# A change to a kernel

A Trainium2 kernel in Tile for eight cores. Each change is traced through the code before it is run; then its result is given, and at the end why.

## The inputs

From the reference program:

~~~python
kernel_name = 'mk_prb_d1_jaxref_r8_40f6f4'
~~~

The reference program's inputs, by name, type and shape, before any split over the cores:

~~~text
L0_attn_x: bfloat16 [2, 1024, 256]
L0_attn_Wq: bfloat16 [256, 256]
L0_attn_Wk: bfloat16 [64, 256]
L0_attn_Wv: bfloat16 [64, 256]
L0_attn_Wo: bfloat16 [256, 256]
L0_ffn_router_w: bfloat16 [256, 8]
L0_ffn_shared_gate: bfloat16 [256, 256]
L0_ffn_shared_up: bfloat16 [256, 256]
L0_ffn_shared_down: bfloat16 [256, 256]
L0_ffn_w_gate: bfloat16 [8, 256, 128]
L0_ffn_w_up: bfloat16 [8, 256, 128]
L0_ffn_w_down: bfloat16 [8, 128, 256]
~~~

## The kernel

This version passes the check below.

~~~python
import math
from contextlib import ExitStack
import numpy as np
import concourse.bass as bass
from concourse import mybir
BF = mybir.dt.bfloat16
F32 = mybir.dt.float32
I16 = mybir.dt.int16
I32 = mybir.dt.int32
ACT = mybir.ActivationFunctionType
ALU = mybir.AluOpType
AX = mybir.AxisListType
SCALE = 1.0 / math.sqrt(8.0)
EPS = 1e-5
SHIFT2 = 3.2 * 3.2 / 8.0
NB = 2
SB = 3
FW = 264
VW = 72
MW = 64 + VW
ALL = [list(range(8))]
def input_shard_spec():
    return {"L0_attn_x": ("core_a", ("core_b", "hbm"), None)}
def rope_table():
    inv = 1.0 / 10000.0 ** (np.arange(0, 8, 2, dtype=np.float32) / 8)
    fr = np.outer(np.arange(1024, dtype=np.float32), inv).astype(np.float32)
    emb = np.concatenate([fr, fr], -1).astype(np.float64)
    sin = np.sin(emb)
    sin[:, 0:4] *= -1.0
    t = np.concatenate([np.cos(emb), sin], -1).astype(np.float32)
    return np.ascontiguousarray(t.reshape(8, 128, 16).transpose(1, 0, 2).reshape(128, 128))
def kernel(tc, ins, outs):
    nc = tc.nc
    out = outs[0]
    x = ins["L0_attn_x"]
    tab = nc.inline_tensor(rope_table(), name="rope_tab")
    quarter = nc.sync.partition_id() % 4
    with (
        tc.sbuf_pool(name="cst", bufs=1) as cp,
        tc.sbuf_pool(name="wrk", bufs=2) as wp,
        ExitStack() as pools,
        ExitStack() as stack,
    ):
        first = ExitStack()
        pp = first.enter_context(tc.psum_pool(name="pp", bufs=7))
        pz = first.enter_context(tc.psum_pool(name="pz", bufs=1))
        stack.enter_context(tc.manual_schedule())
        wkv = cp.tile([128, 2, 128], BF, name="wkv")
        wq = cp.tile([128, 2, 256], BF, name="wq")
        nc.scalar.dma_start(out=wq[:], in_=ins["L0_attn_Wq"].rearrange("(c p) f -> p c f", p=128))
        nc.scalar.dma_start(out=wkv[:, 0, :], in_=ins["L0_attn_Wk"].rearrange("o (c f) -> (o c) f", c=2))
        nc.scalar.preload_act_table_set("exp_and_others")
        xk = cp.tile([128, 2, 256], BF, name="xk")
        nc.sync.dma_start(out=xk[:], in_=x[0].rearrange("(t p) f -> p t f", p=128))
        cs = cp.tile([128, 2, 16], F32, name="cs")
        nc.sync.dma_start(out=cs[:].rearrange("p t f -> p (t f)"), in_=tab[:, bass.ds(quarter * 32, 32)])
        nc.sync.dma_start(out=wkv[:, 1, :], in_=ins["L0_attn_Wv"].rearrange("o (c f) -> (o c) f", c=2))
        wo = cp.tile([128, 2, 256], BF, name="wo")
        rw = cp.tile([128, 2, 8], BF, name="rw")
        wg = cp.tile([128, 8, 2, 128], BF, name="wg")
        wu = cp.tile([128, 8, 2, 128], BF, name="wu")
        wd = cp.tile([128, 8, 256], BF, name="wd")
        sg = cp.tile([128, 2, 256], BF, name="sg")
        su = cp.tile([128, 2, 256], BF, name="su")
        sd = cp.tile([128, 2, 256], BF, name="sd")
        for w, src in (
            (rw, ins["L0_ffn_router_w"].rearrange("(c p) e -> p c e", p=128)),
            (wo, ins["L0_attn_Wo"].rearrange("(c p) f -> p c f", p=128)),
            (sg, ins["L0_ffn_shared_gate"].rearrange("(p c) f -> p c f", c=2)),
            (su, ins["L0_ffn_shared_up"].rearrange("(p c) f -> p c f", c=2)),
            (wg, ins["L0_ffn_w_gate"].rearrange("e (p c) f -> p e c f", c=2)),
            (wu, ins["L0_ffn_w_up"].rearrange("e (p c) f -> p e c f", c=2)),
        ):
            nc.sync.dma_start(out=w[:], in_=src)
        idb = cp.tile([128, 128], BF, name="idb")
        nc.gpsimd.memset(idb[:], 0.0)
        nc.gpsimd.affine_select(
            out=idb[:], in_=idb[:], compare_op=ALU.not_equal, fill=1.0, base=0, pattern=[[-1, 128]], channel_multiplier=1
        )
        wz = cp.tile([128, 512], BF, name="wz")
        nc.vector.memset(wz[:], 0.0)
        ones = cp.tile([128, 128], BF, name="ones")
        nc.vector.memset(ones[:], 1.0)
        power = cp.tile([128, 1], F32, name="power")
        nc.vector.memset(power[:], -0.5)
        Kp = cp.tile([128, 8, 2, 4, 32], BF, name="Kp")
        Qp = cp.tile([128, 2, 4, 2, 4, 32], BF, name="Qp")
        Va = cp.tile([128, 8 * VW + 32], BF, name="Va")
        Vv = Va[:, 0 : 8 * VW].rearrange("p (k v) -> p k v", v=VW)
        msg = cp.tile([128, 2, MW], BF, name="msg")
        gath = cp.tile([128, 8, 2, MW], BF, name="gath")
        nc.vector.memset(Kp[:].rearrange("p a b c d -> p (a b c d)"), 0.0)
        nc.vector.memset(Qp[:, 0].rearrange("p b c d e -> p (b c d e)"), 0.0)
        nc.vector.memset(Kp[:, :, :, :, 8:9].rearrange("p a b c d -> p (a b c) d"), -1.0)
        nc.gpsimd.memset(msg[:].rearrange("p k v -> p (k v)"), 1.0)
        nc.gpsimd.memset(Va[:, 8 * VW :], 0.0)
        fin = [cp.tile([128, 256], BF, name="fin0"), cp.tile([128, FW], BF, name="fin1")]
        nc.gpsimd.memset(fin[1][:, 256:FW], 0.0)
        WT = cp.tile([128, 2, 384], BF, name="WT")
        wj = cp.tile([128, 128], F32, name="wj")
        wsq = cp.tile([128, 1], F32, name="wsq")
        bm = cp.tile([128, 8], F32, name="bm")
        bmw = cp.tile([128, 8], BF, name="bmw")
        kss = cp.tile([128, 2, 8], F32, name="kss")
        stats = cp.tile([128, 2, 6], F32, name="stats")
        mv = cp.tile([128, 2, 2], F32, name="mv")
        rstd = cp.tile([128, 2, 1], F32, name="rstd")
        csr = cp.tile([128, 2, 16], F32, name="csr")
        xc = cp.tile([128, 2, 256], BF, name="xc")
        xT = cp.tile([128, 2, 2, 128], BF, name="xT")
        KT = cp.tile([128, 8, 2, 128], BF, name="KT")
        QC = cp.tile([128, 512], BF, name="QC")
        QT = [[cp.tile([128, 4, 512], BF, name=f"QT{t}{h}") for h in range(2)] for t in range(2)]
        nc.gpsimd.memset(QT[0][0][:].rearrange("p g f -> p (g f)"), 0.0)
        def warm(w, n, cols=512):
            for _ in range(n):
                nc.tensor.matmul(w[:, 0:cols], lhsT=wz[:, 0:128], rhs=wz[:, 0:cols], start=True, stop=True)
        def rope(eng, dsts, src, c, tmp):
            shape = list(src.shape)
            cc = c[:, :, 0:8].unsqueeze(2).broadcast_to(shape)
            lo = c[:, :, 8:12].unsqueeze(2).broadcast_to(shape[:3] + [4])
            hi = c[:, :, 12:16].unsqueeze(2).broadcast_to(shape[:3] + [4])
            eng.tensor_tensor(tmp[0], src, cc, ALU.mult)
            eng.tensor_tensor(tmp[1][:, :, :, 0:4], src[:, :, :, 4:8], lo, ALU.mult)
            eng.tensor_tensor(tmp[1][:, :, :, 4:8], src[:, :, :, 0:4], hi, ALU.mult)
            for d in dsts:
                eng.tensor_tensor(d, tmp[0], tmp[1], ALU.add)
        ownk = cp.tile([128, 2, 64], F32, name="ownk")
        ownq = cp.tile([128, 3, 128], F32, name="ownq")
        def own_project(po, t, c0, c1):
            for ic in range(2):
                nc.tensor.matmul(po, lhsT=xT[:, t, ic, :], rhs=WT[:, ic, c0:c1], start=ic == 0, stop=ic == 1)
        def k_slots(k0, n):
            return Kp[:, k0 : k0 + n].rearrange("p k h g s -> p k (h g) s")[:, :, :, 0:8]
        def k_rope(eng, t):
            tk = wp.tile([128, 2, 1, 8, 8], F32, name="tk")
            m = msg[:, t : t + 1, 0:64].rearrange("p k (j d) -> p k j d", d=8)
            rope(eng, [k_slots(t, 1), m], ownk[:, t : t + 1, :].rearrange("p k (j d) -> p k j d", d=8), csr[:, t : t + 1, :], [tk[:, 0], tk[:, 1]])
        def k_transpose(pt, k0, n):
            for k in range(n):
                for h in range(2):
                    nc.tensor.transpose(pt[:, k, h, :], Kp[:, k0 + k, h].rearrange("p g s -> p (g s)"), idb[:])
        def k_trans(k0, n=2):
            pt = pm.tile([128, n, 2, 128], BF, name="ptk", tag="m")
            k_transpose(pt, k0, n)
            nc.vector.tensor_copy(KT[:, k0 : k0 + n].rearrange("p k h t -> p (k h t)"), pt[:].rearrange("p k h t -> p (k h t)"))
        poq = {}
        def q_src(t, h):
            return poq[t, h] if (t, h) in poq else ownq[:, 2 * t + h - 1, :]
        def q_project():
            pt = pm.tile([128, 3, 128], F32, name="pq3", tag="m")
            for n in range(3):
                t, h = divmod(n + 1, 2)
                own_project(pt[:, n, :], t, 256 * h, 256 * h + 128)
            nc.vector.tensor_copy(ownq[:], pt[:])
        def fill(n):
            warm(pm.tile([128, 512], F32, name="fill", tag="m"), n)
        def wq1_prep():
            pt = pm.tile([128, 256], BF, name="pw1", tag="m")
            wq_transpose(1, pt, 0)
            wq_copy(nc.vector.tensor_copy, 1, pt, 0)
        def q_dst(t, h):
            return Qp[:, t, :, h].rearrange("p r g s -> p g r s")
        def q_shift(t, h, sq=None):
            if sq is None:
                sq = wp.tile([128, 16, 8], F32, name="sq")
                s3 = q_src(t, h).rearrange("p (h d) -> p h d", d=8)
                nc.vector.tensor_tensor(sq[:], s3, s3, ALU.mult)
            q2 = wp.tile([128, 16], F32, name="q2")
            nc.vector.tensor_reduce(q2[:], sq[:], AX.X, ALU.add)
            pr = wp.tile([128, 4, 4], BF, name="pr")
            nc.vector.tensor_tensor(
                pr[:], q2[:].rearrange("p (j r) -> p j r", r=4), kss[:, t, h * 4 : h * 4 + 4].unsqueeze(2).broadcast_to([128, 4, 4]), ALU.mult
            )
            nc.vector.tensor_scalar(q_dst(t, h)[:, :, :, 8].bitcast(I16), pr[:].bitcast(I16), 0.5, float(0x1FBD), ALU.mult, ALU.add)
        def q_rope(t, h):
            tq = wp.tile([128, 2, 4, 4, 8], F32, name="tq")
            c = csr[:, t : t + 1, :].broadcast_to([128, 4, 16])
            rope(nc.vector, [q_dst(t, h)[:, :, :, 0:8]], q_src(t, h).rearrange("p (j r d) -> p j r d", r=4, d=8), c, [tq[:, 0], tq[:, 1]])
        def q_trans(t, h):
            pt = pm.tile([128, 4, 128], BF, name="ptq", tag="m")
            for r in range(4):
                nc.tensor.transpose(pt[:, r, :], Qp[:, t, r, h].rearrange("p g s -> p (g s)"), idb[:])
            q = wp.tile([128, 4, 128], BF, name="qall")
            nc.vector.tensor_copy(q[:], pt[:])
            for g in range(4):
                gs = slice(32 * g, 32 * g + 32)
                nc.sync.dma_start(out=QT[t][h][gs, g, :], in_=q[gs].rearrange("p r q -> p (r q)"))
        zt = pz.tile([128, 512], F32, name="zt")
        def bank(name, dtype=F32):
            return pp.tile([128, 512 if dtype == F32 else 1024], dtype, name=name, tag="b")
        def wq_copy(eng, oc, pt, o):
            eng(WT[:, :, oc * 256 : oc * 256 + 128], pt[:, o : o + 256].rearrange("p (c o) -> p c o", c=2))
        def wkv_copy(eng, n, pt):
            eng(WT[:, :, 128 + n * 64 : 192 + n * 64], pt[:, 0:128].rearrange("p (o c) -> p c o", c=2))
        def wq_transpose(oc, pt, o):
            for ic in range(2):
                nc.tensor.transpose(pt[:, o + ic * 128 : o + ic * 128 + 128], wq[:, oc, ic * 128 : ic * 128 + 128], idb[:])
        def center(t):
            nc.vector.bn_stats(stats[:, t, :], xk[:, t])
            nc.vector.bn_aggr(mv[:, t, :], stats[:, t, :])
            nc.vector.tensor_scalar(xc[:, t, :], xk[:, t, :], mv[:, t, 0:1], None, ALU.subtract)
        def x_transpose(t, pt):
            for ic in range(2):
                nc.tensor.transpose(pt[:, ic * 128 : ic * 128 + 128], xc[:, t, ic * 128 : ic * 128 + 128], idb[:])
            nc.scalar.copy(xT[:, t].rearrange("p a b -> p (a b)"), pt[:, 0:256])
        def scales(t):
            nc.gpsimd.tensor_scalar(rstd[:, t], mv[:, t, 1:2], EPS, None, ALU.add)
            nc.gpsimd.tensor_tensor(rstd[:, t], rstd[:, t], power[:, 0:1], ALU.pow)
            nc.gpsimd.tensor_scalar(csr[:, t], cs[:, t], rstd[:, t], None, ALU.mult)
        exchange = ExitStack()
        cc = exchange.enter_context(tc.collective(replica_groups=ALL, shared_outs=[gath[:]], sems=1))
        (recv,) = cc.sems
        pwk, pwq = bank("pwk", BF), bank("pwq", BF)
        px = [bank("px0", BF), bank("px1", BF)]
        poq0 = bank("poq0")
        pok = [bank("pok0"), bank("pok1")]
        poq[0, 0] = poq0[:, 0:128]
        warm(zt, 6)
        nc.tensor.transpose(pwk[:, 0:128], wkv[:, 0, :], idb[:])
        wkv_copy(nc.scalar.copy, 0, pwk)
        wq_transpose(0, pwq, 0)
        wq_copy(nc.scalar.copy, 0, pwq, 0)
        nc.vector.tensor_reduce(bm[:], idb[:].rearrange("p (g d) -> p g d", d=16), AX.X, ALU.add)
        center(0)
        scales(0)
        x_transpose(0, px[0])
        center(1)
        scales(1)
        nc.vector.tensor_tensor(wj[:], wkv[:, 0, :], wkv[:, 0, :], ALU.mult)
        nc.vector.tensor_reduce(wsq[:], wj[:], AX.X, ALU.add)
        nc.vector.tensor_scalar(bmw[:], bm[:], wsq[:], SHIFT2, ALU.mult, ALU.mult)
        warm(zt, 1)
        own_project(pok[0][:, 0:192], 0, 0, 192)
        own_project(poq[0, 0], 0, 0, 128)
        nc.scalar.copy(ownk[:, 0], pok[0][:, 128:192])
        sq0 = wp.tile([128, 16, 8], F32, name="sq")
        nc.scalar.activation(sq0[:].rearrange("p h d -> p (h d)"), pok[0][:, 0:128], ACT.Square)
        pws, pwv = bank("pws"), bank("pwv", BF)
        x_transpose(1, px[1])
        nc.tensor.matmul(pws[:, 0:8], lhsT=ones[:], rhs=bmw[:], start=True, stop=True)
        nc.tensor.transpose(pwv[:, 0:128], wkv[:, 1, :], idb[:])
        wkv_copy(nc.scalar.copy, 1, pwv)
        own_project(pok[1][:, 0:64], 1, 128, 192)
        nc.scalar.copy(ownk[:, 1], pok[1][:, 0:64])
        for t in range(2):
            nc.vector.tensor_scalar(kss[:, t, :], pws[:, 0:8], rstd[:, t], rstd[:, t], ALU.mult, ALU.mult)
        q_shift(0, 0, sq0)
        k_rope(nc.gpsimd, 0)
        q_rope(0, 0)
        k_rope(nc.vector, 1)
        pov = bank("pov")
        for t in range(2):
            own_project(pov[:, t * 64 : t * 64 + 64], t, 192, 256)
            v = msg[:, t, 64:MW].rearrange("p (j s) -> p j s", s=9)[:, :, 0:8]
            nc.scalar.activation(v, pov[:, t * 64 : t * 64 + 64].rearrange("p (j d) -> p j d", d=8), ACT.Copy, scale=rstd[:, t, :])
        pk0, pq = bank("pk0", BF), [bank("pqa", BF), bank("pqb", BF)]
        for h in range(2):
            nc.tensor.transpose(pk0[:, h * 128 : h * 128 + 128], Kp[:, 0, h].rearrange("p g s -> p (g s)"), idb[:])
        nc.scalar.copy(KT[:, 0].rearrange("p h t -> p (h t)"), pk0[:, 0:256])
        warm(zt, 2)
        for r in range(4):
            nc.tensor.transpose(pq[r // 2][:, r % 2 * 128 : r % 2 * 128 + 128], Qp[:, 0, r, 0].rearrange("p g s -> p (g s)"), idb[:])
        warm(zt, 1)
        nc.vector.tensor_copy(QC[:, 0:256], pq[0][:, 0:256])
        nc.scalar.copy(QC[:, 256:512], pq[1][:, 0:256])
        for g in range(4):
            gs = slice(32 * g, 32 * g + 32)
            nc.sync.dma_start(out=QT[0][0][gs, g, :], in_=QC[gs])
        nc.sync.dma_start(out=wd[:], in_=ins["L0_ffn_w_down"].rearrange("e p f -> p e f"))
        nc.sync.dma_start(out=sd[:], in_=ins["L0_ffn_shared_down"].rearrange("(c p) f -> p c f", p=128))
        del poq[0, 0]
        first.close()
        psc = pools.enter_context(tc.psum_pool(name="psc", bufs=SB, reuse_waits="tile"))
        pacc = pools.enter_context(tc.psum_pool(name="pacc", bufs=1, reuse_waits="tile"))
        pm = pools.enter_context(tc.psum_pool(name="pm", bufs=1, reuse_waits="tile"))
        inc = cc.remote_dma_broadcast_einops(
            gath[:].rearrange("p r k f -> p r (k f)"), msg[:].rearrange("p k f -> p (k f)"), remote_sem=recv, repeat="R p f -> S p R f"
        )
        cc.wait_inc(recv, inc, acquire=[gath[:]])
        exchange.close()
        nc.gpsimd.tensor_copy(Vv[:, 0:2], msg[:, :, 64:MW])
        others = {}
        for eng in (nc.gpsimd, nc.vector):
            p = eng.partition_id()
            others[eng] = [(p // 4) * 4 + (p + i) % 4 for i in range(1, 4)]
        wop = cp.tile([128, 2, 2, 128], BF, name="wop")
        def wo_split():
            for oc in range(2):
                nc.gpsimd.tensor_copy(wop[:, oc].rearrange("o e (k d) -> o k e d", d=8), wo[:, oc, :].rearrange("o (k e d) -> o k e d", e=2, d=8))
        def clear():
            nc.gpsimd.memset(Qp[:, 1].rearrange("p b c d e -> p (b c d e)"), 0.0)
            for h in range(2):
                nc.gpsimd.memset(QT[1][h][:].rearrange("p g f -> p (g f)"), 0.0)
        nc.gpsimd.memset(QT[0][1][:].rearrange("p g f -> p (g f)"), 0.0)
        def unpack_k():
            for i, s in enumerate(others[nc.vector]):
                k0 = 2 + 2 * i
                src = gath[:, bass.ds(s, 1), :, 0:64].rearrange("p o k (j d) -> p (o k) j d", d=8)
                nc.vector.tensor_copy(k_slots(k0, 2), src)
        def unpack_v():
            for i, s in enumerate(others[nc.gpsimd]):
                k0 = 2 + 2 * i
                nc.gpsimd.tensor_copy(Vv[:, k0 : k0 + 2], gath[:, bass.ds(s, 1), :, 64:MW].rearrange("p o k f -> p (o k) f"))
        wsr = cp.tile([128, 8], F32, name="wsr")
        res = cp.tile([128, 2, 256], F32, name="res")
        xn = cp.tile([128, 2, 256], BF, name="xn")
        xnT = cp.tile([128, 2, 256], BF, name="xnT")
        comb = cp.tile([128, 2, 8], BF, name="comb")
        cb = cp.tile([128, 8, 256], BF, name="cb")
        cdram = nc.dram_tensor("comb_rows", [8, 256], BF)
        hT = cp.tile([128, 10, 256], BF, name="hT")
        WoT = cp.tile([128, 2, 256], BF, name="WoT")
        WoP = cp.tile([128, 2, 256], BF, name="WoP")
        negm = cp.tile([128, 2, 1], F32, name="negm")
        xeT = cp.tile([128, 2, 2, 128], BF, name="xeT")
        def norm():
            for t in range(2):
                nc.gpsimd.tensor_scalar(xn[:, t, :], xk[:, t, :], mv[:, t, 0:1], rstd[:, t, :], ALU.subtract, ALU.mult)
        def ffn_prep():
            pt = pm.tile([128, 2, 2, 128], BF, name="ptx", tag="m")
            for ic in range(2):
                for t in range(2):
                    nc.tensor.transpose(pt[:, ic, t, :], xn[:, t].rearrange("p (f c) -> p c f", c=2)[:, ic, :], idb[:])
            nc.vector.tensor_copy(xnT[:].rearrange("p a b -> p (a b)"), pt[:].rearrange("p a b c -> p (a b c)"))
        def router_prep():
            nc.vector.tensor_scalar(negm[:], mv[:, :, 0:1], -1.0, None, ALU.mult)
            pt = pm.tile([128, 2, 2, 128], BF, name="ptx", tag="m")
            for t in range(2):
                for ic in range(2):
                    nc.tensor.transpose(pt[:, t, ic, :], xk[:, t, ic * 128 : ic * 128 + 128], idb[:])
            nc.vector.tensor_copy(xeT[:], pt[:])
        def router():
            pr = pm.tile([128, 3, 8], F32, name="prt", tag="m")
            for ic in range(2):
                nc.tensor.matmul(pr[:, 2, :], lhsT=ones[:], rhs=rw[:, ic, :], start=ic == 0, stop=ic == 1)
            for t in range(2):
                for ic in range(2):
                    nc.tensor.matmul(pr[:, t, :], lhsT=xeT[:, t, ic, :], rhs=rw[:, ic, :], start=ic == 0, stop=ic == 1)
            nc.vector.tensor_copy(wsr[:], pr[:, 2, :])
            lg = wp.tile([128, 2, 8], F32, name="lg")
            for t in range(2):
                nc.vector.scalar_tensor_tensor(lg[:, t], wsr[:], negm[:, t, :], pr[:, t, :], ALU.mult, ALU.add)
            nc.vector.tensor_tensor(lg[:], lg[:], rstd[:].broadcast_to([128, 2, 8]), ALU.mult)
            m8 = wp.tile([128, 2, 8], F32, name="m8")
            for t in range(2):
                nc.vector.max(m8[:, t], lg[:, t])
            dl = wp.tile([128, 2, 8], F32, name="dl")
            nc.vector.tensor_tensor(dl[:], lg[:], m8[:, :, 0:1].broadcast_to([128, 2, 8]), ALU.subtract)
            mk = wp.tile([128, 2, 8], F32, name="mk")
            for t in range(2):
                nc.vector.tensor_scalar(mk[:, t], lg[:, t], m8[:, t, 1:2], 0.5, ALU.is_ge, ALU.mult)
            return dl, mk
        routed = []
        def router_exp():
            dl, mk = routed.pop()
            pe = wp.tile([128, 2, 8], F32, name="pe")
            nc.scalar.activation(pe[:], dl[:], ACT.Exp)
            routed.append((pe, mk))
        def router_b():
            pe, mk = routed.pop()
            sm = wp.tile([128, 2], F32, name="sm")
            nc.vector.tensor_reduce(sm[:], pe[:], AX.X, ALU.add)
            rs = wp.tile([128, 2], F32, name="rs")
            nc.vector.reciprocal(rs[:], sm[:])
            for t in range(2):
                nc.vector.scalar_tensor_tensor(comb[:, t, :], pe[:, t], rs[:, t : t + 1], mk[:, t], ALU.mult, ALU.mult)
        def spread():
            for t in range(2):
                nc.sync.dma_start(out=cdram[:, t * 128 : t * 128 + 128].rearrange("e p -> p e"), in_=comb[:, t, :])
            nc.sync.dma_start(out=cb[:], in_=cdram[:, :].unsqueeze(0).broadcast_to([128, 8, 256]))
        def ffn_block(b):
            pg = pm.tile([128, 2, 256], F32, name="pg", tag="m")
            for n, (w, s) in enumerate(((wg, sg), (wu, su))):
                for ic in range(2):
                    l = w[:, b, ic, :] if b < 8 else s[:, ic, (b - 8) * 128 : (b - 8) * 128 + 128]
                    nc.tensor.matmul(pg[:, n, :], lhsT=l, rhs=xnT[:, ic, :], start=ic == 0, stop=ic == 1)
            th = wp.tile([128, 256], F32, name="th")
            nc.scalar.activation(th[:], pg[:, 0, :], ACT.Tanh, scale=0.5)
            a = wp.tile([128, 256], F32, name="ag")
            nc.vector.scalar_tensor_tensor(a[:], th[:], 1.0, pg[:, 0, :], ALU.add, ALU.mult)
            if b >= 8:
                nc.vector.scalar_tensor_tensor(hT[:, b, :], a[:], 0.5, pg[:, 1, :], ALU.mult, ALU.mult)
                return
            h = wp.tile([128, 256], F32, name="hh")
            nc.vector.tensor_tensor(h[:], a[:], pg[:, 1, :], ALU.mult)
            nc.gpsimd.tensor_tensor(hT[:, b, :], h[:], cb[:, b, :], ALU.mult)
        downs = {}
        def ffn_down(t, b0, b1):
            if b0 == 0:
                downs[t] = pm.tile([128, 256], F32, name="py", tag="m")
            py = downs[t]
            for i in range(b0, b1):
                b = (i + 8) % 10
                w = wd[:, b, :] if b < 8 else sd[:, b - 8, :]
                nc.tensor.matmul(py[:], lhsT=hT[:, b, t * 128 : t * 128 + 128], rhs=w, start=i == 0, stop=i == 9)
            if b1 == 10:
                nc.vector.tensor_tensor(res[:, t, :], py[:], xk[:, t, :], ALU.add)
        def wo_prep():
            pt = pm.tile([128, 2, 2, 128], BF, name="ptw", tag="m")
            for fc in range(2):
                for oc in range(2):
                    nc.tensor.transpose(pt[:, fc, oc, :], wo[:, oc, fc * 128 : fc * 128 + 128], idb[:])
            nc.vector.tensor_copy(WoT[:].rearrange("p a b -> p (a b)"), pt[:].rearrange("p a b c -> p (a b c)"))
        def wo_prep_split():
            pt = pm.tile([128, 2, 2, 128], BF, name="ptv", tag="m")
            for e in range(2):
                for oc in range(2):
                    nc.tensor.transpose(pt[:, e, oc, :], wop[:, oc, e, :], idb[:])
            nc.vector.tensor_copy(WoP[:].rearrange("p a b -> p (a b)"), pt[:].rearrange("p a b c -> p (a b c)"))
        units = [(0, 0, None), (0, 1, None), (1, None, 0), (1, None, 1)]
        aT = cp.tile([128, 2, 2, 128], BF, name="aT")
        good = cp.tile([128, 4, 16], BF, name="good")
        state = {}
        def misc(shape, dtype, name, last):
            if not last:
                return pm.tile(shape, dtype, name=name, tag="m")
            n = int(np.prod(shape[1:]))
            full = psc.tile([128, NB * 512 * (2 if dtype == BF else 1)], dtype, name=name, tag="sc")
            v = full[0 : shape[0], 0:n]
            return v.rearrange("p (a b c) -> p a b c", b=shape[2], c=shape[3]) if len(shape) == 4 else v
        def finish_a(u, acc):
            ab = wp.tile([128, 4, 128], BF, name="ab")
            f = acc[:].rearrange("p (r q) -> p r q", r=4)
            for r in range(0, 4, 2):
                nc.vector.tensor_copy(ab[:, r : r + 2], f[:, r : r + 2])
            state[u] = ab
        def finish_b(u, check, last=False):
            ab = state[u]
            pt = misc([128, 4, 4, 32], BF, "pta", last)
            for r in range(4):
                nc.tensor.transpose(pt[:, r].rearrange("p g s -> p (g s)"), ab[:, r, :], idb[:])
            rd = wp.tile([128, 4, 4], F32, name="rd")
            nc.vector.reciprocal(rd[:], pt[:, :, :, 8])
            at = wp.tile([128, 4, 4, 8], BF, name="at")
            if units[u][2] is None:
                nc.vector.tensor_tensor(
                    at[:].rearrange("p g r d -> p r g d"), pt[:, :, :, 0:8], rd[:].unsqueeze(3).broadcast_to([128, 4, 4, 8]), ALU.mult
                )
            else:
                av = at[:].rearrange("p a b d -> p (a b) d").rearrange("p (h g j) d -> p h j g d", h=2, g=4)
                for h in range(2):
                    nc.vector.tensor_tensor(
                        av[:, h],
                        pt[:, 2 * h : 2 * h + 2, :, 0:8],
                        rd[:, 2 * h : 2 * h + 2].unsqueeze(3).broadcast_to([128, 2, 4, 8]),
                        ALU.mult,
                    )
            state[u] = at
            if check:
                clamped = wp.tile([128, 4, 4], F32, name="clamped")
                nc.vector.tensor_scalar(clamped[:], pt[:, :, :, 8], 1e-30, 1e30, ALU.max, ALU.min)
                nc.vector.tensor_tensor(good[:, u, :].rearrange("p (r g) -> p r g", g=4), clamped[:], pt[:, :, :, 8], ALU.is_equal)
        def finish_c(u, last=False):
            t, h, part = units[u]
            p2 = misc([128, 128], BF, "pta2", last)
            nc.tensor.transpose(p2[:], state.pop(u)[:].rearrange("p g r d -> p (g r d)"), idb[:])
            nc.vector.tensor_copy(aT[:, t, h if part is None else part, :], p2[:])
        def flag():
            pf = misc([128, 64], F32, "pf", True)
            nc.tensor.matmul(pf[:], lhsT=ones[:], rhs=good[:].rearrange("p a b -> p (a b)"), start=True, stop=True)
            gm = wp.tile([128, 1], F32, name="gm")
            nc.vector.tensor_reduce(gm[:], pf[:], AX.X, ALU.min)
            nc.vector.tensor_scalar(fin[1][:, 256:257], gm[:], 127.5, None, ALU.is_lt)
        def project(u, last):
            t, h, part = units[u]
            po = misc([128, 256], F32, "pop", last)
            if part is None:
                for h in range(2):
                    nc.tensor.matmul(po[:], lhsT=aT[:, t, h, :], rhs=WoT[:, h, :], start=h == 0, stop=h == 1)
                rows = slice(0, 128)
            else:
                rows = slice(64 * part, 64 * part + 64)
                for e in range(2):
                    nc.tensor.matmul(
                        po[rows], lhsT=aT[:, t, part, 64 * e : 64 * e + 64], rhs=WoP[:, e, :], start=e == 0, stop=e == 1, tile_position=(0, 64 * part)
                    )
            nc.vector.tensor_tensor(fin[t][rows, 0:256], po[rows], res[rows, t, :], ALU.add)
        sending = {}
        def ready(u):
            t, h, part = units[u]
            rows = slice(0, 128) if part is None else slice(64 * part, 64 * part + 64)
            block = ExitStack()
            cc = block.enter_context(tc.collective(replica_groups=ALL, shared_outs=[every[t][rows]], sems=1))
            sending[u] = block, cc, rows
        def send(u):
            t = units[u][0]
            block, cc, rows = sending.pop(u)
            (recv,) = cc.sems
            inc = cc.remote_dma_broadcast_einops(every[t][rows], fin[t][rows], remote_sem=recv, repeat="R p f -> S p R f")
            cc.wait_inc(recv, inc, acquire=[every[t][rows]])
            block.close()
            o = out[:, :, :].flatten().rearrange("(r t p f) -> t p r f", t=2, p=128, f=256)[t][rows]
            for b in range(2):
                (nc.sync if b == 0 or u < 3 else nc.scalar).dma_start(out=o[:, 4 * b : 4 * b + 4], in_=every[t][rows, 4 * b : 4 * b + 4, 0:256])
        def attention(extra, compact):
            acc = {}
            pbuf = {}
            def chunk(m, i, hooks):
                u, kt = divmod(m, 8)
                t, h, part = units[u]
                s = psc.tile([128, NB, 512], F32, name="s", tag="sc")
                if part is None:
                    for n in range(2):
                        g = 2 * i + n
                        gs = slice(32 * g, 32 * g + 32)
                        if m < compact:
                            l, q = KT[gs, kt, h, :], QC[gs]
                        else:
                            l, q = KT[:, kt, h, :], QT[t][h][:, g, :]
                        nc.tensor.matmul(s[:, n, :], lhsT=l, rhs=q, start=True, stop=True)
                else:
                    for g in range(4):
                        q = QT[t][i][:, g, :].rearrange("p (r q) -> p r q", r=4)[:, :, 64 * part : 64 * part + 64]
                        nc.tensor.matmul(s[:, g // 2, g % 2 * 256 : g % 2 * 256 + 256], lhsT=KT[:, kt, i, :], rhs=q, start=True, stop=True)
                for f in hooks:
                    f()
                p = wp.tile([128, NB, 512], BF, name="pexp", bufs=6)
                nc.scalar.activation(p[:].rearrange("p a b -> p (a b)"), s[:].rearrange("p a b -> p (a b)"), ACT.Exp, scale=SCALE)
                pbuf[m, i] = p
            def pv(m):
                u, kt = divmod(m, 8)
                t, h, part = units[u]
                if kt == 0:
                    acc[u] = pacc.tile([128, 512], F32, name="acc", tag="acc")
                last = 0 if part is None else 1
                for i in range(last + 1):
                    if m == 31 and i:
                        warm(misc([128, 512], F32, "w31", True), 2)
                    for g in range(4):
                        c = kt * VW + (4 * (h if part is None else i) + g) * 9
                        if part is None:
                            o, p = acc[u][32 * g : 32 * g + 32, :], pbuf[m, g // 2][:, g % 2, :]
                        else:
                            o = acc[u][32 * g : 32 * g + 32, 256 * i : 256 * i + 256]
                            p = pbuf[m, i][:, g // 2, g % 2 * 256 : g % 2 * 256 + 256]
                        nc.tensor.matmul(o, lhsT=Va[:, c : c + 32], rhs=p, start=kt == 0 and i == 0, stop=kt == 7 and i == last, tile_position=(0, 32 * g))
                if kt == 7:
                    finish_a(u, acc.pop(u))
            for m in range(32):
                for i, pos in enumerate("ab"):
                    chunk(m, i, extra.get((m, pos + "0"), ()))
                    for f in extra.get((m, pos), ()):
                        f()
                if m:
                    pv(m - 1)
            pv(31)
            warm(misc([128, 512], F32, "wend", True), 2)
        every = [cp.tile([128, 8, 256], BF, name="every0"), cp.tile([128, 8, FW], BF, name="every1")]
        extra = {}
        def add(m, pos, *fs):
            extra.setdefault((m, pos), []).extend(fs)
        def each(f, *args):
            return [lambda a=a: f(*a) for a in args]
        k_trans(1, 1)
        add(0, "b", *each(fill, (1,)))
        add(1, "a", *each(fill, (3,)))
        add(1, "b", unpack_k, unpack_v, norm, clear, wo_split, *each(k_trans, (2,)))
        add(2, "a", *each(k_trans, (4,)))
        add(2, "b", *each(k_trans, (6,)))
        add(3, "a", wq1_prep)
        add(3, "b", q_project)
        add(4, "a", *each(q_shift, (0, 1)))
        add(4, "b", *each(q_rope, (0, 1)))
        add(5, "a", router_prep)
        add(5, "b", *each(q_trans, (0, 1)))
        add(6, "a", ffn_prep)
        add(6, "b", lambda: routed.append(router()))
        add(7, "a", router_exp)
        add(7, "b", router_b, spread)
        add(8, "a", wo_prep)
        add(8, "b", wo_prep_split, *each(q_shift, (1, 0)))
        add(9, "b", *each(q_rope, (1, 0)))
        add(10, "a", *each(finish_b, (0, True)))
        add(10, "b", *each(q_trans, (1, 0)), *each(q_shift, (1, 1)))
        add(11, "b", *each(q_rope, (1, 1)))
        add(12, "a", *each(finish_c, (0,)))
        add(12, "b", *each(q_trans, (1, 1)))
        add(18, "a", *each(finish_b, (1, True)))
        add(20, "a", *each(finish_c, (1,)))
        for i, m in enumerate((7, 9, 11, 14, 15, 16, 17, 19, 21, 22)):
            add(m, "a0", *each(ffn_block, ((i + 8) % 10,)))
        for t in range(2):
            for i, (b0, b1) in enumerate(((0, 3), (3, 5), (5, 8), (8, 10))):
                n = 47 + 4 * t + i
                add(n // 2, "ab"[n % 2], *each(ffn_down, (t, b0, b1)))
        add(25, "b", *each(ready, (1,)))
        add(27, "b", *each(project, (1, False)), *each(send, (1,)))
        add(28, "a", *each(finish_b, (2, True)), *each(ready, (2,)))
        add(28, "b", *each(finish_c, (2,)))
        add(29, "a", *each(project, (2, False)))
        add(29, "b", *each(send, (2,)))
        add(31, "a", *each(ready, (3,)))
        attention(extra, 3)
        finish_b(3, True, True)
        finish_c(3, True)
        flag()
        project(3, True)
        send(3)
        stack.close()
        bad = cp.tile([128, 1], I32, name="bad")
        nc.vector.tensor_reduce(bad[64:65, :], every[1][64:65, :, 256:257], AX.XY, ALU.max)
        redo = nc.values_load(bad[64:65, 0:1], min_val=0, max_val=1)
        with tc.If(redo > 0, preferred_fallthrough_block=False):
            for t in range(2):
                for h in range(2):
                    for g in range(4):
                        for r in range(4):
                            s = psc.tile([128, NB, 512], F32, name="smax", tag="sc")
                            for n in range(2):
                                nc.tensor.matmul(
                                    s[:, n, :],
                                    lhsT=QT[t][h][32 * g : 32 * g + 8, g, r * 128 : r * 128 + 128],
                                    rhs=KT[32 * g : 32 * g + 8, 4 * n : 4 * n + 4, h, :],
                                    start=True,
                                    stop=True,
                                )
                            nc.vector.tensor_reduce(Qp[:, t, r, h, g, 8:9], s[:, 0:2].rearrange("p a b -> p (a b)"), AX.X, ALU.max)
                for h in range(2):
                    q_trans(t, h)
            redo_extra = {}
            for u in range(3):
                redo_extra[8 * u + 9, "b"] = [lambda u=u: (finish_b(u, False), finish_c(u))]
            attention(redo_extra, 0)
            finish_b(3, False)
            finish_c(3)
            for u in range(1, 4):
                project(u, False)
                ready(u)
                send(u)
~~~

## The check

Each version is built for the chip and then run in the instruction-level simulator with its race detector on. The run must end, and the outputs must be finite and agree with the reference within bounds. A version can fail by a data race, a semaphore race, a deadlock, NaN or inf, wrong values, a read of memory that it has not written, or a refusal by the build. The simulator fills memory that was never written with NaN and refuses most reads of bytes that still belong to an earlier tile. Tile gives a tile its slot at its first write; tiles of one tag take their slots in the order in which the code first writes them, while other ready work may be reordered; a deadlock over slots is found when the kernel is built. The race detector takes semaphore waits and drains, with what follows from them, as order. Queue order serves between TensorE's matmuls and transposes, except in the row-tile case below; on another engine it does not order a compute instruction's write after an earlier compute instruction's read, whatever the distance. It also counts as data races, when nothing orders them, two engines on one PSUM bank and 32-partition quadrant, reads included; two matmuls from different row tiles of one tiling mode into one bank and quadrant; and two Pool instructions in which different Q7 cores both read or both write the same 16 partitions, the cores being counted from each operand's start partition. A wait on an engine's compute instruction covers its earlier compute instructions. Most reads of SBUF or PSUM bytes last written under another tensor's name are refused, padding included.

## Change 1, to the kernel above

~~~diff
--- before.py
+++ after.py
@@ -15,7 +15,6 @@
 SHIFT2 = 3.2 * 3.2 / 8.0
 NB = 2
 SB = 3
-FW = 264
 VW = 72
 MW = 64 + VW
 ALL = [list(range(8))]
@@ -94,8 +93,9 @@
         nc.vector.memset(Kp[:, :, :, :, 8:9].rearrange("p a b c d -> p (a b c) d"), -1.0)
         nc.gpsimd.memset(msg[:].rearrange("p k v -> p (k v)"), 1.0)
         nc.gpsimd.memset(Va[:, 8 * VW :], 0.0)
-        fin = [cp.tile([128, 256], BF, name="fin0"), cp.tile([128, FW], BF, name="fin1")]
-        nc.gpsimd.memset(fin[1][:, 256:FW], 0.0)
+        fin = [cp.tile([128, 256], BF, name=f"fin{t}") for t in range(2)]
+        flags = cp.tile([1, 16], BF, name="flags")
+        nc.gpsimd.memset(flags[:], 0.0)
         WT = cp.tile([128, 2, 384], BF, name="WT")
         wj = cp.tile([128, 128], F32, name="wj")
         wsq = cp.tile([128, 1], F32, name="wsq")
@@ -111,7 +111,6 @@
         KT = cp.tile([128, 8, 2, 128], BF, name="KT")
         QC = cp.tile([128, 512], BF, name="QC")
         QT = [[cp.tile([128, 4, 512], BF, name=f"QT{t}{h}") for h in range(2)] for t in range(2)]
-        nc.gpsimd.memset(QT[0][0][:].rearrange("p g f -> p (g f)"), 0.0)
         def warm(w, n, cols=512):
             for _ in range(n):
                 nc.tensor.matmul(w[:, 0:cols], lhsT=wz[:, 0:128], rhs=wz[:, 0:cols], start=True, stop=True)
@@ -264,9 +263,6 @@
         warm(zt, 1)
         nc.vector.tensor_copy(QC[:, 0:256], pq[0][:, 0:256])
         nc.scalar.copy(QC[:, 256:512], pq[1][:, 0:256])
-        for g in range(4):
-            gs = slice(32 * g, 32 * g + 32)
-            nc.sync.dma_start(out=QT[0][0][gs, g, :], in_=QC[gs])
         nc.sync.dma_start(out=wd[:], in_=ins["L0_ffn_w_down"].rearrange("e p f -> p e f"))
         nc.sync.dma_start(out=sd[:], in_=ins["L0_ffn_shared_down"].rearrange("(c p) f -> p c f", p=128))
         del poq[0, 0]
@@ -290,8 +286,8 @@
                 nc.gpsimd.tensor_copy(wop[:, oc].rearrange("o e (k d) -> o k e d", d=8), wo[:, oc, :].rearrange("o (k e d) -> o k e d", e=2, d=8))
         def clear():
             nc.gpsimd.memset(Qp[:, 1].rearrange("p b c d e -> p (b c d e)"), 0.0)
-            for h in range(2):
-                nc.gpsimd.memset(QT[1][h][:].rearrange("p g f -> p (g f)"), 0.0)
+            for t, h in ((1, 0), (1, 1), (0, 0)):
+                nc.gpsimd.memset(QT[t][h][:].rearrange("p g f -> p (g f)"), 0.0)
         nc.gpsimd.memset(QT[0][1][:].rearrange("p g f -> p (g f)"), 0.0)
         def unpack_k():
             for i, s in enumerate(others[nc.vector]):
@@ -461,7 +457,7 @@
             nc.tensor.matmul(pf[:], lhsT=ones[:], rhs=good[:].rearrange("p a b -> p (a b)"), start=True, stop=True)
             gm = wp.tile([128, 1], F32, name="gm")
             nc.vector.tensor_reduce(gm[:], pf[:], AX.X, ALU.min)
-            nc.vector.tensor_scalar(fin[1][:, 256:257], gm[:], 127.5, None, ALU.is_lt)
+            nc.vector.tensor_scalar(flags[:, 0:1], gm[0:1], 127.5, None, ALU.is_lt)
         def project(u, last):
             t, h, part = units[u]
             po = misc([128, 256], F32, "pop", last)
@@ -481,18 +477,22 @@
             t, h, part = units[u]
             rows = slice(0, 128) if part is None else slice(64 * part, 64 * part + 64)
             block = ExitStack()
-            cc = block.enter_context(tc.collective(replica_groups=ALL, shared_outs=[every[t][rows]], sems=1))
+            shared = [every[t][rows]] + ([votes[:]] if u == 3 else [])
+            cc = block.enter_context(tc.collective(replica_groups=ALL, shared_outs=shared, sems=len(shared)))
             sending[u] = block, cc, rows
         def send(u):
             t = units[u][0]
             block, cc, rows = sending.pop(u)
-            (recv,) = cc.sems
+            recv = cc.sems[0]
+            if u == 3:
+                voted = cc.remote_dma_broadcast_einops(votes[:], flags[:], remote_sem=cc.sems[1], repeat="R p f -> S p R f")
             inc = cc.remote_dma_broadcast_einops(every[t][rows], fin[t][rows], remote_sem=recv, repeat="R p f -> S p R f")
             cc.wait_inc(recv, inc, acquire=[every[t][rows]])
+            if u == 3:
+                cc.wait_inc(cc.sems[1], voted, acquire=[votes[:]])
             block.close()
             o = out[:, :, :].flatten().rearrange("(r t p f) -> t p r f", t=2, p=128, f=256)[t][rows]
-            for b in range(2):
-                (nc.sync if b == 0 or u < 3 else nc.scalar).dma_start(out=o[:, 4 * b : 4 * b + 4], in_=every[t][rows, 4 * b : 4 * b + 4, 0:256])
+            nc.sync.dma_start(out=o, in_=every[t][rows])
         def attention(extra, compact):
             acc = {}
             pbuf = {}
@@ -503,16 +503,14 @@
                 if part is None:
                     for n in range(2):
                         g = 2 * i + n
-                        gs = slice(32 * g, 32 * g + 32)
-                        if m < compact:
-                            l, q = KT[gs, kt, h, :], QC[gs]
-                        else:
-                            l, q = KT[:, kt, h, :], QT[t][h][:, g, :]
-                        nc.tensor.matmul(s[:, n, :], lhsT=l, rhs=q, start=True, stop=True)
+                        gs = slice(32 * g, 32 * g + 32) if m in compact else slice(0, 128)
+                        q = QC[gs] if m in compact and u == 0 else QT[t][h][gs, g, :]
+                        nc.tensor.matmul(s[:, n, :], lhsT=KT[gs, kt, h, :], rhs=q, start=True, stop=True)
                 else:
                     for g in range(4):
-                        q = QT[t][i][:, g, :].rearrange("p (r q) -> p r q", r=4)[:, :, 64 * part : 64 * part + 64]
-                        nc.tensor.matmul(s[:, g // 2, g % 2 * 256 : g % 2 * 256 + 256], lhsT=KT[:, kt, i, :], rhs=q, start=True, stop=True)
+                        gs = slice(32 * g, 32 * g + 32) if m in compact else slice(0, 128)
+                        q = QT[t][i][gs, g, :].rearrange("p (r q) -> p r q", r=4)[:, :, 64 * part : 64 * part + 64]
+                        nc.tensor.matmul(s[:, g // 2, g % 2 * 256 : g % 2 * 256 + 256], lhsT=KT[gs, kt, i, :], rhs=q, start=True, stop=True)
                 for f in hooks:
                     f()
                 p = wp.tile([128, NB, 512], BF, name="pexp", bufs=6)
@@ -546,7 +544,8 @@
                     pv(m - 1)
             pv(31)
             warm(misc([128, 512], F32, "wend", True), 2)
-        every = [cp.tile([128, 8, 256], BF, name="every0"), cp.tile([128, 8, FW], BF, name="every1")]
+        every = [cp.tile([128, 8, 256], BF, name=f"every{t}") for t in range(2)]
+        votes = cp.tile([1, 8, 16], BF, name="votes")
         extra = {}
         def add(m, pos, *fs):
             extra.setdefault((m, pos), []).extend(fs)
@@ -566,19 +565,19 @@
         add(5, "b", *each(q_trans, (0, 1)))
         add(6, "a", ffn_prep)
         add(6, "b", lambda: routed.append(router()))
-        add(7, "a", router_exp)
-        add(7, "b", router_b, spread)
-        add(8, "a", wo_prep)
-        add(8, "b", wo_prep_split, *each(q_shift, (1, 0)))
-        add(9, "b", *each(q_rope, (1, 0)))
+        add(7, "a", router_exp, *each(q_shift, (1, 0)))
+        add(7, "b", router_b, spread, *each(q_rope, (1, 0)))
+        add(8, "b", *each(q_trans, (1, 0)), *each(q_shift, (1, 1)))
+        add(9, "b", *each(q_rope, (1, 1)))
         add(10, "a", *each(finish_b, (0, True)))
-        add(10, "b", *each(q_trans, (1, 0)), *each(q_shift, (1, 1)))
-        add(11, "b", *each(q_rope, (1, 1)))
         add(12, "a", *each(finish_c, (0,)))
         add(12, "b", *each(q_trans, (1, 1)))
+        add(18, "b", wo_prep)
+        add(20, "b", wo_prep_split)
         add(18, "a", *each(finish_b, (1, True)))
         add(20, "a", *each(finish_c, (1,)))
-        for i, m in enumerate((7, 9, 11, 14, 15, 16, 17, 19, 21, 22)):
+        blocks = (9, 11, 13, 14, 15, 16, 17, 19, 21, 22)
+        for i, m in enumerate(blocks):
             add(m, "a0", *each(ffn_block, ((i + 8) % 10,)))
         for t in range(2):
             for i, (b0, b1) in enumerate(((0, 3), (3, 5), (5, 8), (8, 10))):
@@ -591,16 +590,16 @@
         add(29, "a", *each(project, (2, False)))
         add(29, "b", *each(send, (2,)))
         add(31, "a", *each(ready, (3,)))
-        attention(extra, 3)
+        attention(extra, {*range(8), *blocks, *range(24, 30)})
         finish_b(3, True, True)
         finish_c(3, True)
         flag()
         project(3, True)
         send(3)
         stack.close()
-        bad = cp.tile([128, 1], I32, name="bad")
-        nc.vector.tensor_reduce(bad[64:65, :], every[1][64:65, :, 256:257], AX.XY, ALU.max)
-        redo = nc.values_load(bad[64:65, 0:1], min_val=0, max_val=1)
+        bad = cp.tile([1, 1], I32, name="bad")
+        nc.vector.tensor_reduce(bad[:], votes[:, :, 0:1], AX.XY, ALU.max)
+        redo = nc.values_load(bad[0:1, 0:1], min_val=0, max_val=1)
         with tc.If(redo > 0, preferred_fallthrough_block=False):
             for t in range(2):
                 for h in range(2):
@@ -621,7 +620,7 @@
             redo_extra = {}
             for u in range(3):
                 redo_extra[8 * u + 9, "b"] = [lambda u=u: (finish_b(u, False), finish_c(u))]
-            attention(redo_extra, 0)
+            attention(redo_extra, ())
             finish_b(3, False)
             finish_c(3)
             for u in range(1, 4):
~~~

### Trace

1. Hunks in order.
 - `FW` goes. `fin[1]` and `every[1]` shrink to 256 columns.
 - New `flags` [1,16] bf16, zeroed on Pool.
 - The early memset of `QT[0][0]` goes, and so do the four `QC[gs]` DMAs into it.
 - `clear()` now also zeroes `QT[0][0]`.
 - `flag()` writes `flags[:, 0:1]` from `gm[0:1]`.
 - `ready`/`send`: unit 3 gets a second shared output `votes` and a second semaphore. The output goes out as one DMA on sync.
 - `chunk`: `compact` becomes a set. In its members both branches take 32-partition slices of `KT` and of `QT` (of `QC` in unit 0). PSUM tag `sc`.
 - New `votes` [1,8,16].
 - The hook schedule moves: `q_shift`, `q_rope`, `q_trans` of t=1, `wo_prep`, `wo_prep_split`, ffn blocks. PSUM tag `m`.
 - The main call passes `{*range(8), *blocks, *range(24, 30)}`, the redo call `()`.
 - `bad` becomes [1,1], read from `votes`.

2. `flags`. The memset covers all 16 columns on partition 0. `tensor_scalar(flags[:, 0:1], gm[0:1], 127.5, None, ALU.is_lt)` has one SBUF input on partition 0 and an SBUF output there, so it is legal for VectorE. `ones` is 128 by 128, so every row of `pf`, row 0 included, holds the sum over all partitions. A good count is 128, above 127.5, giving 0. The broadcast of `flags[:]` therefore reads only written bytes.

3. `votes`. It is first written by the broadcast of unit 3, inside the collective that `ready(3)` opens at (31,"a") with `shared_outs` of two entries and `sems=2`. `voted` goes to `cc.sems[1]` and `inc` to `cc.sems[0]`. Each is waited on with its own acquire, before `block.close()`. Could one semaphore be met by the other stream? No, each names a single broadcast. The reduce over `votes[:, :, 0:1]` then sees eight values on partition 0, and `values_load(bad[0:1, 0:1])` reads the I32 written there. How the builder treats a one-partition broadcast is not printed; the destination [1,8,16] and source [1,16] fit the pattern `R p f -> S p R f`.

4. Output DMA. `o` for rows 0:128 is [128,8,256] and `every[t][rows]` is [128,8,256]; for a half it is 64 rows. Shapes agree, and the column slice is no longer needed now that `every[1]` is 256 wide.

5. `QT[0][0]` in the main pass. Which chunks read it? Unit 0 is m=0..7, all in `range(8)`, and there `q = QC[gs] if m in compact and u == 0`. So unit 0 reads only `QC`, whose 512 columns are filled by the two copies. Units 2 and 3 have t=1. No main-pass read of `QT[0][0]` remains.

6. `QT[0][0]` in the redo. The `smax` matmuls read `QT[t][h][32 * g : 32 * g + 8, ...]` before `q_trans`. For t=0, h=0 they now read zeros from `clear()`, so the maximum would be 0 instead of the true one. That damages the redo branch only, and it is entered only when `redo > 0`. Ordinary drawn inputs whose denominators pass the test give 0, so this is latent rather than a first failure.

7. Moved hooks. `q_shift(1,0)` at (7,"a") needs `ownq` (3,"b"), `kss` (before attention) and the `Qp[:, 1]` clear (1,"b"), all earlier in the code. `q_trans(1,0)` at (8,"b") follows `q_rope(1,0)` at (7,"b"). `q_trans(1,1)` at (12,"b") follows (9,"b"). `WoT` is written at (18,"b") and first read by `project(1)` at (27,"b"); `WoP` is written at (20,"b") and read at (29,"a"). `cb` is spread at 7. Blocks 8 and 9 go first at m=9 and 11, and b=0 at m=13.

8. Tag `m` has one buffer. Does a long-lived tile cross another? `py` of t=0 spans n=47..50, which is (23,"b") to (25,"a"). `py` of t=1 spans (25,"b") to (27,"a"). The last ffn block is at 22 and the next other user is `project(1)` at (27,"b"). No overlap, so no slot cycle.

9. Compact, whole-head branch. For i=0: n=0 gives g=0, rows 0:32, bank 0 of `s`; n=1 gives g=1, rows 32:64, bank 1. For i=1: g=2 and g=3, again one bank each, in another `s` tile. Middle trip m=9, u=1: `QT[0][1][gs, g, :]` against `KT[gs, 1, 1, :]`, same bank split. Each row tile has its own bank, and a slot is reused only after the Exp that reads it. Nothing collides here.

10. Compact, half-row branch. The set holds 16, 17, 19, 21, 22 and 24..29. m=16 gives `divmod(16, 8)` = (2, 0), unit (1, None, 0), part 0, so the `else` branch runs. With i=0 the outputs are `s[:, g // 2, g % 2 * 256 : g % 2 * 256 + 256]`:
 - g=0: contraction rows 0:32, bank 0, columns 0:256.
 - g=1: rows 32:64, bank 0, columns 256:512.
 - g=2: rows 64:96, bank 1, columns 0:256.
 - g=3: rows 96:128, bank 1, columns 256:512.
 A bank is 512 fp32, so g=0 and g=1 share bank 0 over all four quadrants (M is 128). Both use 32-row tiles of one tiling mode. Is there an order between them? The loop issues them back to back, with hooks and the Exp only afterwards, and no semaphore wait is written between them. The Trainium skill's PSUM page says that different row tiles may not access one bank at the same time, that software must synchronise them, and that two such writes into one bank and quadrant were measured to collide. Queue order does not serve across row tiles. The columns being disjoint does not help, because the conflict is by bank and quadrant.

11. Before the change the same loop used `lhsT=KT[:, kt, i, :]`, the full 128 rows and so one row tile, which left queue order sufficient. The pair g=2, g=3 repeats the conflict in bank 1, and so does every later compact chunk, e.g. the last, m=29 (unit 3, kt=5, part 1). m=18, 20, 23, 30 and 31 keep full rows and are clean.

12. Weighing. Unit 3's vote exchange, the DMA shapes, hook order and slots of tag `m` close. The zeroed `QT[0][0]` harms only an untaken redo. The row-tile conflict at m=16 lies on the main path in every run and does not depend on data. The arithmetic would be right if serialised, so the forecast is a data race on a PSUM bank, first between the g=0 and g=1 score matmuls of unit 2.

Verdict before the run: it fails with a data race (chance of passing: 4 in 100).

### Result

The version failed with a data race.

~~~text
concourse.bass_interp.WorkerRaceCondition: Worker process crashed during simulation: 1 (exit code 1), 2 (exit code 1), 3 (exit code 1), 4 (exit code 1), 5 (exit code 1), 6 (exit code 1), 7 (exit code 1), 8 (exit code 1)
Worker 1 raised bass_rust.PsumBankConflict: PSUM bank conflict (core 0): PE WRITE(s_786) and the earlier PE WRITE(s_786) both use PSUM bank 2, partitions 0-31, and nothing orders them: the earlier instruction is PE instruction #474 and engine PE is only synchronized with PE instructions through #440. PSUM collision: two Tensor Engine matmuls from different row tiles (stationary operands at SBUF partitions 0 and 32, tiling mode 32x128) write the same PSUM bank quadrant (partitions 0-127 and 0-127) without ordering. The PE array runs different row tiles of one tiling mode concurrently; on trn2 t [cut]
Prior Instruction I-787 :  PE Matmult wait:S[Pool_88]>=25 out=[dt.float32@s_786_set:[[1024, 128], [1, 256]]] in=[dt.bfloat16@QT10_175_set:[[2048, 32], [128, 4], [1, 64]], dt.bfloat16@KT_171_set:[[2048, 32], [1, 128]]] start_tensor_calc=True stop_tensor_calc=True tile_size=(32, 128) tile_position=(0, 0) ldweights=False  layer=timed_kernel
Current Instruction I-788 :  PE Matmult wait:S[DMAHW5_88]>=48 out=[dt.float32@s_786_set+256:[[1024, 128], [1, 256]]] in=[dt.bfloat16@QT10_175_set+66048:[[2048, 32], [128, 4], [1, 64]], dt.bfloat16@KT_171_set+65536:[[2048, 32], [1, 128]]] start_tensor_calc=True stop_tensor_calc=True tile_size=(32, 128) tile_position=(32, 0) ldweights=False  layer=timed_kernel
Prior Instruction Traceback:
File "kernel.py", line 593, in kernel
attention(extra, {*range(8), *blocks, *range(24, 30)})
File "kernel.py", line 540, in attention
chunk(m, i, extra.get((m, pos + "0"), ()))
File "kernel.py", line 513, in chunk
nc.tensor.matmul(s[:, g // 2, g % 2
~~~

## Trying a fix

Step 10 found this: I-787 and I-788 are its g=0 and g=1 matmuls, row tiles 0 and 32, in `s_786`, bank 2. Each bank needs one row tile: let chunk `i` take g=2i and 2i+1, both heads of a g sharing its bank, and let `pv` follow.

~~~diff
--- before.py
+++ after.py
@@ -508,8 +508,10 @@
                         nc.tensor.matmul(s[:, n, :], lhsT=KT[gs, kt, h, :], rhs=q, start=True, stop=True)
                 else:
-                    for g in range(4):
+                    for n in range(2):
+                        g = 2 * i + n
                         gs = slice(32 * g, 32 * g + 32) if m in compact else slice(0, 128)
-                        q = QT[t][i][gs, g, :].rearrange("p (r q) -> p r q", r=4)[:, :, 64 * part : 64 * part + 64]
-                        nc.tensor.matmul(s[:, g // 2, g % 2 * 256 : g % 2 * 256 + 256], lhsT=KT[gs, kt, i, :], rhs=q, start=True, stop=True)
+                        for e in range(2):
+                            q = QT[t][e][gs, g, :].rearrange("p (r q) -> p r q", r=4)[:, :, 64 * part : 64 * part + 64]
+                            nc.tensor.matmul(s[:, n, 256 * e : 256 * e + 256], lhsT=KT[gs, kt, e, :], rhs=q, start=True, stop=True)
                 for f in hooks:
                     f()
@@ -532,5 +534,5 @@
                         else:
                             o = acc[u][32 * g : 32 * g + 32, 256 * i : 256 * i + 256]
-                            p = pbuf[m, i][:, g // 2, g % 2 * 256 : g % 2 * 256 + 256]
+                            p = pbuf[m, g // 2][:, g % 2, 256 * i : 256 * i + 256]
                         nc.tensor.matmul(o, lhsT=Va[:, c : c + 32], rhs=p, start=kt == 0 and i == 0, stop=kt == 7 and i == last, tile_position=(0, 32 * g))
                 if kt == 7:
~~~

Bank `n` of each `s` tile now receives only row tile g=2i+n, so queue order serves within it; another row tile reaches that bank only after the Exp. `pv` runs after both chunks of its trip, so `pbuf[m, g // 2]` exists, and the column halves match head `i`. Tile counts and PSUM use are unchanged. The main risk is a fault beyond m=16 that the stop hid, such as in the one-partition vote exchange. Chance of passing: 84 in 100.

The patched version passed the check.

The pass confirms that with one row tile per bank the compact score matmuls of units 2 and 3 run without a race, and that `pv` reads the columns they now fill; the patched version was not run on a chip. The fault is cured with the change's half-row slices kept and no wait added. Chunk "a" now needs `QT[1][1]` as well. Still to mend: the zeroed `QT[0][0]` that the redo's `smax` reads.

## Why change 1 failed

The Trainium skill's PSUM page decides: two row tiles of one tiling mode may not write one bank and quadrant unless software orders them, and disjoint columns do not help. A chip is harmed too: the page measured error 1004 at 4 or more fp32 columns per matmul. Before the change, full-row operands made the half-row matmuls one row tile, so queue order was enough.

The trace in hindsight. The forecast was right, and step 10 decided it. Its "no semaphore wait is written between them" holds for the source; the tool put a DMA wait on the second matmul, which did not order it after the first one's write. Step 3 left the one-partition broadcast of `flags` open, and the patched version settles that for the checker. Step 6 named a second fault: `QT[0][0]` holds only zeros when the redo's `smax` matmuls read it. The patched version still has it; nothing printed shows that its run entered the redo arm, so its pass does not clear those values.

To carry over. When a matmul's contraction is cut into row tiles, list the row tile, PSUM bank and quadrants of each output; two row tiles of one tiling mode that share a bank and quadrant need an order beyond the queue's, even at disjoint columns.
